# A change to a kernel

A Trainium2 kernel in raw Bass. Each change is traced through the code before it is run; then its result is given, and at the end why.

## The inputs

From the reference program:

~~~python
kernel_name = 'mk_flamingo_gated_d1_seqx_r8_9073a9'
~~~

The reference program's inputs, by name, type and shape:

~~~text
x: float32 [32, 64, 512]
ctx_4096: float32 [32, 64, 512]
g_xattn: float32 [1]
g_ffn: float32 [1]
L0_xattn_Wq: float32 [4096, 512]
L0_xattn_Wk: float32 [1024, 512]
L0_xattn_Wv: float32 [1024, 512]
L0_xattn_Wd: float32 [512, 4096]
L0_ffn_gate_w: float32 [1792, 512]
L0_ffn_gate_su: float32 [1792, 4]
L0_ffn_gate_sv: float32 [4, 512]
L0_ffn_up_w: float32 [1792, 512]
L0_ffn_up_su: float32 [1792, 4]
L0_ffn_up_sv: float32 [4, 512]
L0_ffn_down_w: float32 [512, 1792]
L0_ffn_down_su: float32 [512, 4]
L0_ffn_down_sv: float32 [4, 1792]
~~~

## The kernel

This version passes the check below. Parts that the changes do not touch are left out, as marked.

~~~python
from contextlib import ExitStack
import concourse.bass as bass
from concourse import mybir
F32 = mybir.dt.float32
F32R = mybir.dt.float32r
ALU = mybir.AluOpType
ACT = mybir.ActivationFunctionType
AX = mybir.AxisListType
ds = bass.ds
P = 128
B, S, D = 32, 64, 512
T = B * S
TT = T // P
KC = D // P
HKV, G, DK = 8, 4, 128
C = 256
NCH = T // C
CB = C // S
CT = C // P
NU = HKV * NCH
NORM = NU - NCH + 3
I = 1792
NJ = I // P
NP = 3 * NJ
FC = 512
NFC = T // FC
FT = FC // P
NIG = NJ // 2
R = 4
SCALE = float(DK) ** -0.5
MASKED = -3.0e38
EPS = 1e-5
def bass_flamingo_gated_block(nc, x, ctx_t, g_xattn, g_ffn, w1, wq, wd, wf, sf_l, sf_r, out):
    with ExitStack() as es:
        def sb(name, shape, dt=F32, stack=es):
            return stack.enter_context(nc.sbuf_tensor(name, shape, dt))
        def sem(name):
            return es.enter_context(nc.semaphore(name))
        kd = nc.dram_tensor("k_scratch", [HKV, NCH, P, C], F32).ap()
        vd = nc.dram_tensor("v_scratch", [HKV, NCH, P, CT, DK], F32).ap()
        ed = nc.dram_tensor("ffn_eff_scratch", [NP, P, D], F32).ap()
# ... lines 42 to 56 left out
        X = sb("X", [P, TT, D])
# ... lines 58 to 67 left out
            c_hi = [sb(f"c_hi{p}", [P, KC, C], F32R, one) for p in range(2)]
            c_lo = [sb(f"c_lo{p}", [P, KC, C], F32R, one) for p in range(2)]
            k_st = sb("k_st", [P, HKV, C], F32, one)
            v_st = sb("v_st", [P, 2, 4, CT, DK], F32, one)
        with ExitStack() as two:
            wq_hi = sb("wq_hi", [P, G, KC, DK], F32R, two)
            wq_lo = sb("wq_lo", [P, G, KC, DK], F32R, two)
            wq_raw = sb("wq_raw", [P, G, KC, DK], F32, two)
            k_sb = sb("k_sb", [P, C], F32, two)
            v_raw = sb("v_raw", [P, 2, CT, DK], F32, two)
            q_sb = sb("q_sb", [P, CB, G, S], F32, two)
            prob = sb("prob", [P, CB * G // 2, S], F32, two)
            wd_hi = sb("wd_hi", [P, 2, G, D], F32R, two)
            wd_lo = sb("wd_lo", [P, 2, G, D], F32R, two)
            wd_raw = sb("wd_raw", [P, G, D], F32, two)
            e_raw = sb("e_raw", [P, D], F32, two)
            e_eff = sb("e_eff", [P, D], F32, two)
            el_raw = sb("el_raw", [P, P], F32, two)
            er_raw = sb("er_raw", [P, D], F32, two)
            el = sb("el", [P, P], F32R, two)
            er = sb("er", [P, D], F32R, two)
            pt_hh = sb("pt_hh", [P, 2, CT, G * S], F32R, two)
            pt_lo = sb("pt_lo", [P, CT, G * S], F32R, two)
            v_hl = sb("v_hl", [P, 2, CT, DK], F32R, two)
            o_hi = sb("o_hi", [P, G, C], F32R, two)
            o_lo = sb("o_lo", [P, G, C], F32R, two)
        with ExitStack() as three:
            d_hi = [sb(f"d_hi{t}", [P, FC], F32R, three) for t in range(2)]
            d_lo = [sb(f"d_lo{t}", [P, FC], F32R, three) for t in range(2)]
            s_sb = [sb(f"s_sb{t}", [P, FC], F32, three) for t in range(2)]
            d_sb = [sb(f"d_sb{t}", [P, FC], F32, three) for t in range(2)]
            sb("over_attention", [P, 4, D], F32, three)
            sb("over_k_v_q_prob", [P, 9, C], F32, three)
            gu_hi = [sb(f"gu_hi{t}", [P, 2, KC, P], F32R, three) for t in range(2)]
            sb("over_wd_hi1", [P, G, D], F32, three)
            gu_lo = [sb(f"gu_lo{t}", [P, 2, KC, P], F32R, three) for t in range(2)]
            sb("over_wd_lo1", [P, G, D], F32, three)
            dn_hi = [sb(f"dn_hi{t}", [P, D], F32R, three) for t in range(2)]
            dn_lo = [sb(f"dn_lo{t}", [P, D], F32R, three) for t in range(2)]
            f_raw = [sb(f"f_raw{t}", [P, 3, D], F32, three) for t in range(1)]
            sb("over_attention_2", [P, 38, P], F32, three)
            f_raw.append(sb("f_raw1", [P, 3, D], F32, three))
        bank = [es.enter_context(nc.psum_tensor(f"bank{i}", [P, 512], F32)) for i in range(8)]
        d_x = sem("d_x")
        d_g = sem("d_g")
        W1_PARTS = [(0, 1), (1, 2)] + [(n, n + 2) for n in range(2, HKV + 2 * KC, 2)]
        d_w1 = [sem(f"d_w1_{n}") for n in range(len(W1_PARTS))]
        d_c0, a_c0, v_c0 = sem("d_c0"), sem("a_c0"), sem("v_c0")
        d_c = sem("d_c")
        d_ko = [sem(f"d_ko{n}") for n in range(4)]
        d_vo = [sem(f"d_vo{n}") for n in range(2)]
        d_k, d_v, d_wq, d_wd = sem("d_k"), sem("d_v"), sem("d_wq"), sem("d_wd")
# ... lines 120 to 127 left out
        a_tanh, a_w1, a_chi, a_k, a_xt = sem("a_tanh"), sem("a_w1"), sem("a_chi"), sem("a_k"), sem("a_xt")
        v_wk, v_wvh, v_wv, v_v = sem("v_wk"), sem("v_wvh"), sem("v_wv"), sem("v_v")
        v_bn, v_ln, v_eps, v_xn, v_xt = sem("v_bn"), sem("v_ln"), sem("v_eps"), sem("v_xn"), sem("v_xt")
        p_k, p_v, p_xt = sem("p_k"), sem("p_v"), sem("p_xt")
        p_q, p_s, p_pt, p_o, p_y, p_e = sem("p_q"), sem("p_s"), sem("p_pt"), sem("p_o"), sem("p_y"), sem("p_e")
        a_q, a_exp, a_pt, a_o, a_wq, a_wd = (sem("a_q"), sem("a_exp"), sem("a_pt"), sem("a_o"), sem("a_wq"),
                                             sem("a_wd"))
        v_add, v_max, v_sub, v_sum, v_inv, v_p = (sem("v_add"), sem("v_max"), sem("v_sub"), sem("v_sum"),
                                                  sem("v_inv"), sem("v_p"))
        v_o, v_y, v_e, v_lr = sem("v_o"), sem("v_y"), sem("v_e"), sem("v_lr")
        a_v, v_vl, v_pt = sem("a_v"), sem("v_vl"), sem("v_pt")
        p_g = [sem(f"p_g{t}") for t in range(2)]
        p_d, p_yf = sem("p_d"), sem("p_yf")
        a_s, a_d = sem("a_s"), sem("a_d")
        a_f = [sem(f"a_f{t}") for t in range(2)]
        v_m, v_d, v_yf = sem("v_m"), sem("v_d"), sem("v_yf")
        def w1_loaded(eng, n):
            eng.wait_ge(d_w1[n // 2 + 1 if n else 0], 16)
        def d_used(eng, u, t):
            eng.wait_ge(p_d if t == 0 else p_yf, u if t == 0 else FT * u)
        def f32(ap):
            return ap.bitcast(F32)
        def three_pass(eng, to, pairs, waits=()):
            terms = [t for (ah, al), (bh, bl) in pairs for t in ((ah, bh), (ah, bl), (al, bh))]
            for n, (a, b) in enumerate(terms):
                for pair, semaphore, value in waits:
                    if n == 3 * pair:
                        eng.wait_ge(semaphore, value)
                last = eng.matmul(to, a, b, start=(n == 0), stop=(n == len(terms) - 1))
            return last
        def ln_stats(v, tile, m):
            if not (isinstance(m, int) and m == 0):
                v.wait_ge(v_xn, 2 * m)
            for p in range(2):
                v.bn_stats(bn[:, p, :], X[:, ds(tile + p, 1), :].rearrange("p a d -> p (a d)")).then_inc(v_bn, 1)
            v.wait_ge(v_bn, 2 * m + 2)
            v.tensor_tensor(mean[:, :], bn[:, :, 1], bn[:, :, 4], ALU.add).then_inc(v_ln, 1)
            v.tensor_tensor(half_gap[:, :], bn[:, :, 1], bn[:, :, 4], ALU.subtract).then_inc(v_ln, 1)
            v.tensor_tensor(veps[:, :], bn[:, :, 2], bn[:, :, 5], ALU.add).then_inc(v_ln, 1)
            v.wait_ge(v_ln, 6 * m + 3)
            v.tensor_scalar(mean[:, :], mean[:, :], 0.5, None, ALU.mult).then_inc(v_ln, 1)
            v.scalar_tensor_tensor(half_gap[:, :], half_gap[:, :], 0.25, half_gap[:, :], ALU.mult,
                                   ALU.mult).then_inc(v_ln, 1)
            v.tensor_scalar(veps[:, :], veps[:, :], 1.0 / D, EPS, ALU.mult, ALU.add).then_inc(v_ln, 1)
            v.wait_ge(v_ln, 6 * m + 6)
            v.tensor_tensor(veps[:, :], veps[:, :], half_gap[:, :], ALU.add).then_inc(v_eps, 1)
        def ln_pow(g, m):
            g.wait_ge(v_eps, m + 1)
            g.tensor_tensor(rstd[:, :], veps[:, :], neg_half[:, :], ALU.pow).then_inc(g_pow, 1)
        def ln_apply(v, tile, m):
            if not (isinstance(m, int) and m == 0):
                v.wait_ge(p_xt, 2 * m)
            v.wait_ge(g_pow, m + 1)
            for p in range(2):
                v.tensor_scalar(xn[:, p, :], X[:, ds(tile + p, 1), :].rearrange("p a d -> p (a d)"),
                                mean[:, p:p + 1], rstd[:, p:p + 1], ALU.subtract, ALU.mult).then_inc(v_xn, 1)
        def ln_transpose(t, n, p, bk, lag):
            if not (isinstance(n, int) and n < lag):
                t.wait_ge(v_xt, n - lag + 1)
            t.wait_ge(v_xn, n + 1)
            for k in range(KC):
                last = t.transpose(bk[:, k * P:(k + 1) * P], xn[:, p, k * P:(k + 1) * P], ident[:, :])
            last.then_inc(p_xt, 1)
        def ln_hi(a, tile, n, bk):
            a.wait_ge(p_xt, n + 1)
            a.activation(xt_hi[:, :, ds(tile * P, P)], bk[:, :].rearrange("p (k t) -> p k t", k=KC),
                         ACT.Copy).then_inc(a_xt, 1)
        def ln_lo(v, tile, n, bk):
            v.wait_ge(a_xt, n + 1)
            v.tensor_tensor(xt_lo[:, :, ds(tile * P, P)], bk[:, :].rearrange("p (k t) -> p k t", k=KC),
                            f32(xt_hi[:, :, ds(tile * P, P)]), ALU.subtract).then_inc(v_xt, 1)
        block = es.enter_context(nc.Block())
        @block.sync
        def _(sp):
            def load_c(c):
                sp.wait_ge(a_chi, c)
                sp.wait_ge(c_split, c)
                sp.dma_start(c_raw[:, :, :], ctx_t[ds(c, 1)].rearrange("a p k t -> (a p) k t")).then_inc(d_c, 16)
            def store_k(c):
                for n in range(4):
                    sp.wait_ge(a_k, 4 * c + n + 1)
                    sp.dma_start(kd.rearrange("h c p t -> c p h t")[ds(c, 1)].rearrange("a p h t -> (a p) h t")
                                 [:, 2 * n:2 * n + 2, :],
                                 k_st[:, 2 * n:2 * n + 2, :]).then_inc(d_ko[n], 16)
            def store_v(c):
                for n in range(2):
                    sp.wait_ge(v_v, 4 * c + 2 * n + 2)
                    sp.dma_start(vd.rearrange("h c p t d -> c p h (t d)")[ds(c, 1)]
                                 .rearrange("a p h n -> (a p) h n")[:, 4 * n:4 * n + 4, :],
                                 v_st[:, n, :, :, :].rearrange("p h t d -> p h (t d)")).then_inc(d_vo[n], 16)
            def load_w1(part):
                i, j = W1_PARTS[part]
                sp.dma_start(w1_raw[:, i:j, :], w1[i:j].rearrange("n p d -> p n d")).then_inc(d_w1[part], 16)
# ... lines 221 to 236 left out
                load_c(c + 2)
                store_k(c)
                store_v(c)
            store_k(NCH - 2)
            store_v(NCH - 2)
            def load_k(u):
                sp.dma_start(k_sb[:, :], kd.rearrange("h c p t -> (h c) p t")[ds(u, 1)]
                             .rearrange("a p t -> (a p) t")).then_inc(d_k, 16)
            def load_v(u):
                for copy in range(2):
                    sp.dma_start(v_raw[copy * S:(copy + 1) * S, :, :, :].rearrange("p b t d -> p b (t d)"),
                                 vd.rearrange("h c (b p) t d -> (h c) p b (t d)", b=2)[ds(u, 1)]
                                 .rearrange("a p b n -> (a p) b n")).then_inc(d_v, 16)
            def load_e(m):
                sp.dma_start(e_raw[:, :], wf[ds(m, 1)].rearrange("a p d -> (a p) d")).then_inc(d_e, 16)
            def load_lr(m):
                sp.dma_start(el_raw[:, :], sf_l[ds(m, 1)].rearrange("a p d -> (a p) d")).then_inc(d_lr, 16)
                sp.dma_start(er_raw[:, :], sf_r[ds(m, 1)].rearrange("a p d -> (a p) d")).then_inc(d_lr, 16)
            for n in range(4):
                sp.wait_ge(d_ko[n], 16 * (NCH - 1))
            for n in range(2):
                sp.wait_ge(d_vo[n], 16 * (NCH - 1))
            sp.wait_ge(p_k, 4 * NCH)
            load_k(0)
            load_v(0)
            store_k(NCH - 1)
            store_v(NCH - 1)
            sp.wait_ge(p_v, 4 * NCH)
            load_lr(0)
            load_e(0)
            def unit_dmas(i, e_now, e_next):
                sp.wait_ge(v_vl, 2 * i + 2)
                load_v(i + 1)
                sp.wait_ge(p_s, i + 1)
                load_k(i + 1)
                if e_next:
                    sp.wait_ge(v_lr, 5 * i + 5)
                    load_lr(i + 1)
                if e_now:
                    sp.wait_ge(v_e, i + 1)
                    sp.dma_start(ed[ds(i, 1)].rearrange("a p d -> (a p) d"), e_eff[:, :]).then_inc(d_eo, 16)
                if e_next:
                    load_e(i + 1)
            for n in range(4):
                sp.wait_ge(d_ko[n], 16 * NCH)
            for n in range(2):
                sp.wait_ge(d_vo[n], 16 * NCH)
            with sp.Fori(0, NP - 1) as i:
                unit_dmas(i, True, True)
            unit_dmas(NP - 1, True, False)
            def load_f(ig, t):
                sp.dma_start(f_raw[t][:, :, :], ed.rearrange("(j n) p d -> j p n d", n=3)[ds(2 * ig + t, 1)]
                             .rearrange("a p n d -> (a p) n d")).then_inc(d_f[t], 16)
            sp.wait_ge(d_eo, 16 * NP)
            for t in range(2):
                load_f(0, t)
            with sp.Fori(NP, NU - 1) as i:
                unit_dmas(i, False, False)
            with sp.Fori(1, NIG) as ig:
                for t in range(2):
                    sp.wait_ge(g_f[t], 3 * ig)
                    load_f(ig, t)
            with sp.Fori(0, NFC - 1) as c:
                sp.wait_ge(v_yf, FT * ((NIG - 1) * NFC + c + 1))
                sp.dma_start(out[ds(FT * c, FT)].rearrange("n p d -> p n d"),
                             X[:, ds(FT * c, FT), :]).then_inc(d_out, 16)
            for n in range(TT - FT, TT):
                sp.wait_ge(v_yf, FT * (NIG - 1) * NFC + n + 1)
# ... lines 305 to 307 left out
        def _(pe):
            pe.wait_ge(g_const, 6)
            def keys(c, p, first):
# ... lines 311 to 313 left out
                for h in range(HKV):
# ... lines 315 to 323 left out
                    if h % 2:
                        last.then_inc(p_k, 1)
            def values(c, p, first):
                for n in range(4):
                    half, t = n // 2, n % 2
                    if first and t == 0:
                        pe.wait_ge(v_wv, 4 * (half + 1))
                    if not (first and n < 2):
                        pe.wait_ge(v_v, 4 * c + n - 1)
                    three_pass(pe, bank[2 + t][:, :],
                               [((c_hi[p][:, k, t * P:(t + 1) * P], c_lo[p][:, k, t * P:(t + 1) * P]),
                                 (wv_hi[:, half, k, :], wv_lo[:, half, k, :])) for k in range(KC)]).then_inc(p_v, 1)
            def transposes(m):
                for p in range(2):
                    ln_transpose(pe, 2 * m + p, p, bank[4 + p], 2)
# ... lines 339 to 342 left out
            def chunk(c, q):
                keys(c, q, False)
                transposes(c - 2)
                values(c, q, False)
# ... lines 347 to 351 left out
            def queries(u):
                at = ds((u % NCH) * C, C)
                if isinstance(u, int):
                    pe.wait_ge(a_xt, 2 * u + 2)
                    pe.wait_ge(v_xt, 2 * u + 2)
                for e in range(G):
                    if e % 2 == 0 and not (isinstance(u, int) and u == 0):
                        pe.wait_ge(a_q, 2 * u + e // 2 - 1)
                    pe.wait_ge(g_wq, 4 * (u // NCH) + e + 1)
                    last = three_pass(pe, bank[e // 2][:, (e % 2) * C:(e % 2 + 1) * C],
                                      [((wq_hi[:, e, k, :], wq_lo[:, e, k, :]), (xt_hi[:, k, at], xt_lo[:, k, at]))
                                       for k in range(KC)])
                    if e % 2:
                        last.then_inc(p_q, 1)
            def effective(m):
                pe.wait_ge(v_lr, 5 * m + 5)
                if not (isinstance(m, int) and m == 0):
                    pe.wait_ge(v_e, m)
                pe.matmul(bank[3][:, :], el[:, :], er[:, :], start=True, stop=True).then_inc(p_e, 1)
            def prob_transposes(u):
                pe.wait_ge(v_p, u + 1)
                for s in range(4):
                    last = pe.transpose(bank[2][:, s * P:(s + 1) * P],
                                        prob[:, 2 * s:2 * s + 2, :].rearrange("p b k -> p (b k)"), ident[:, :])
                last.then_inc(p_pt, 1)
            def output(u, t):
                if t == 0:
                    pe.wait_ge(a_o, 2 * u + 2)
                    pe.wait_ge(v_o, 2 * u + 2)
                    pe.wait_ge(g_wd, 4 * (u // NCH) + 4)
                par = (u // NCH) % 2
                if not (isinstance(u, int) and u == 0):
                    pe.wait_ge(v_y, 2 * u + t - 1)
                three_pass(pe, bank[6 + t][:, :],
                           [((o_hi[:, e, t * P:(t + 1) * P], o_lo[:, e, t * P:(t + 1) * P]),
                             (wd_hi[:, ds(par, 1), e, :].rearrange("p a d -> p (a d)"),
                              wd_lo[:, ds(par, 1), e, :].rearrange("p a d -> p (a d)"))) for e in range(G)]
                           ).then_inc(p_y, 1)
            def weighted_values(u):
                pe.wait_ge(a_pt, 4 * u + 4)
                pe.wait_ge(v_pt, 2 * u + 2)
                pe.wait_ge(v_vl, 2 * u + 2)
                if not (isinstance(u, int) and u == 0):
                    pe.wait_ge(v_o, 2 * u)
                for t in range(CT):
                    for b in range(2):
                        pe.matmul(bank[4 + b][:, t * 256:(t + 1) * 256], v_hl[:, b, t, :], pt_hh[:, b, t, :],
                                  start=True, stop=False)
                    for b in range(2):
                        last = pe.matmul(bank[4 + b][:, t * 256:(t + 1) * 256], v_hl[b * S:(b + 1) * S, b, t, :],
                                         pt_lo[b * S:(b + 1) * S, t, :], start=False, stop=True)
                last.then_inc(p_o, 1)
            def scores(u):
                pe.wait_ge(a_q, 2 * u + 2)
                pe.wait_ge(d_k, 16 * (u + 1))
                if not (isinstance(u, int) and u == 0):
                    pe.wait_ge(v_pt, 2 * u)
                for t in range(CT):
                    for e in range(2):
                        for b in range(2):
                            n = (t * 2 + e) * 2 + b
                            cb = 2 * t + b
                            last = pe.matmul(bank[2][:, n * S:(n + 1) * S],
                                             q_sb[:, cb, 2 * e:2 * e + 2, :].rearrange("p e s -> p (e s)"),
                                             k_sb[:, cb * S:(cb + 1) * S], start=True, stop=True)
                last.then_inc(p_s, 1)
            def gate_or_up(ig, c, t, n):
                u = NFC * ig + c
                if isinstance(ig, int) and ig == 0:
                    pe.wait_ge(a_xt, TT + FT * (c + 1))
                    pe.wait_ge(v_xt, TT + FT * (c + 1))
                pe.wait_ge(g_f[t], 3 * ig + 2)
                if not (isinstance(u, int) and u == 0):
                    pe.wait_ge(v_m, 2 * u + t - 1)
                at = ds(c * FC, FC)
                return three_pass(pe, bank[2 * t + n][:, :],
                                  [((gu_hi[t][:, n, k, :], gu_lo[t][:, n, k, :]), (xt_hi[:, k, at], xt_lo[:, k, at]))
                                   for k in range(KC)])
            def gate_up(ig, c, t):
                gate_or_up(ig, c, t, 0)
                gate_or_up(ig, c, t, 1).then_inc(p_g[t], 1)
            def step(i, with_e=False, norm_of=None):
                if isinstance(i, int) and i == NU:
                    pe.wait_ge(a_q, 2 * NU)
                    gate_up(0, 0, 0)
                elif not (isinstance(i, int) and i == 2):
                    queries(i)
                output(i - 2, 0)
                if norm_of is not None:
                    ln_transpose(pe, 2 * norm_of + TT, 0, bank[3], 1)
                prob_transposes(i - 1)
                output(i - 2, 1)
                if norm_of is not None:
                    ln_transpose(pe, 2 * norm_of + TT + 1, 1, bank[3], 1)
                if with_e:
                    effective(i - 1)
                weighted_values(i - 1)
                if not (isinstance(i, int) and i >= NU):
                    scores(i)
            pe.wait_ge(a_k, 4 * NCH)
            queries(0)
            transposes(NCH - 2)
            pe.wait_ge(v_v, 4 * NCH)
            scores(0)
            queries(1)
            transposes(NCH - 1)
            prob_transposes(0)
            queries(2)
            effective(0)
            weighted_values(0)
            scores(1)
            step(2, True)
            pe.wait_ge(a_xt, TT)
            pe.wait_ge(v_xt, TT)
            with pe.Fori(3, NP + 1) as i:
                step(i, True)
            with pe.Fori(NP + 1, NORM) as i:
                step(i)
            with pe.Fori(NORM, NU) as i:
                step(i, norm_of=i - NORM)
            step(NU, norm_of=NU - NORM)
            pe.wait_ge(v_pt, 2 * NU)
            gate_or_up(0, 0, 1, 0)
            for t in range(CT):
                output(NU - 1, t)
                ln_transpose(pe, 2 * TT - 4 + t, t, bank[3], 1)
            gate_up(0, 1, 0)
            pe.wait_ge(v_o, 2 * NU)
            transposes(TT - 1)
            pe.wait_ge(v_xt, 2 * TT - 2)
            gate_or_up(0, 0, 1, 1).then_inc(p_g[1], 1)
            def down(ig, c, t):
# ... lines 484 to 486 left out
                for n in range(FT):
# ... lines 488 to 492 left out
                    if t == 1:
                        last.then_inc(p_yf, 1)
                if t == 0:
                    last.then_inc(p_d, 1)
            pe.wait_ge(v_y, 2 * NU)
            pe.wait_ge(v_xt, 2 * TT)
            down(0, 0, 0)
            down(0, 0, 1)
# ... lines 501 to 519 left out
        def _(a):
            def chi(c, p):
                a.wait_ge(d_c, 16 * (c + 1))
                if not (isinstance(c, int) and c < 2):
                    a.wait_ge(p_v, 4 * (c - 1))
                a.activation(c_hi[p][:, :, :], c_raw[:, :, :], ACT.Copy).then_inc(a_chi, 1)
            def keys_out(c, first):
                for n in range(4):
                    a.wait_ge(p_k, 4 * c + n + 1)
                    if not first:
                        a.wait_ge(d_ko[n], 16 * c)
                    a.activation(k_st[:, 2 * n:2 * n + 2, :],
                                 bank[n % 2][:, :].rearrange("p (h t) -> p h t", h=2), ACT.Copy).then_inc(a_k, 1)
            a.wait_ge(d_c0, 16)
            a.activation(c_hi[0][:, :2, :], c_raw[:, :2, :], ACT.Copy).then_inc(a_c0, 1)
            for n in range(HKV):
                if n == 1:
                    a.wait_ge(d_c, 16)
                    a.activation(c_hi[0][:, 2:, :], c_raw[:, 2:, :], ACT.Copy).then_inc(a_chi, 1)
                w1_loaded(a, n)
                a.activation(wk_hi[:, n, :, :].rearrange("p k d -> p (k d)"), w1_raw[:, n, :],
                             ACT.Copy).then_inc(a_w1, 1)
            chi(1, 1)
            keys_out(0, True)
# ... lines 544 to 547 left out
            def norm_hi(m):
                for p in range(2):
                    ln_hi(a, 2 * m + p, 2 * m + p, bank[4 + p])
            def chunk(c, q, last):
                if not last:
                    chi(c + 1, 1 - q)
                keys_out(c, False)
                norm_hi(c - 2)
# ... lines 556 to 562 left out
            def split_queries(h):
                a.wait_ge(d_wq, 16 * (h + 1))
                if not (isinstance(h, int) and h == 0):
                    a.wait_ge(p_q, 2 * NCH * h)
                for e in range(G):
                    a.activation(wq_hi[:, e, :, :].rearrange("p k d -> p (k d)"),
                                 wq_raw[:, e, :, :].rearrange("p k d -> p (k d)"), ACT.Copy).then_inc(a_wq, 1)
            def split_output(h):
                a.wait_ge(d_wd, 16 * (h + 1))
                for e in range(G):
                    a.activation(wd_hi[:, ds(h % 2, 1), e, :].rearrange("p a d -> p (a d)"), wd_raw[:, e, :],
                                 ACT.Copy).then_inc(a_wd, 1)
            def queries_out(u):
                if not (isinstance(u, int) and u == 0):
                    a.wait_ge(p_s, u)
                for n in range(2):
                    a.wait_ge(p_q, 2 * u + n + 1)
                    a.activation(q_sb[:, :, 2 * n:2 * n + 2, :].rearrange("p b e s -> p e b s"),
                                 bank[n][:, :].rearrange("p (e b s) -> p e b s", e=2, b=CB),
                                 ACT.Copy).then_inc(a_q, 1)
            def exponentials(u):
                a.wait_ge(v_sub, u + 1)
                a.activation(prob[:, :, :], prob[:, :, :], ACT.Exp, scale=SCALE).then_inc(a_exp, 1)
            def probs_hi(u):
                a.wait_ge(p_pt, u + 1)
                if not (isinstance(u, int) and u == 0):
                    a.wait_ge(p_o, u)
                for b in range(2):
                    a.activation(pt_hh[b * S:(b + 1) * S, b, :, :].rearrange("p t k -> p (t k)"),
                                 bank[2][b * S:(b + 1) * S, :], ACT.Copy).then_inc(a_pt, 1)
                for b in range(2):
                    a.wait_ge(a_pt, 4 * u + b + 1)
                    a.activation(pt_hh[(1 - b) * S:(2 - b) * S, b, :, :], f32(pt_hh[b * S:(b + 1) * S, b, :, :]),
                                 ACT.Copy).then_inc(a_pt, 1)
            def values_hi(u):
                a.wait_ge(d_v, 32 * (u + 1))
                if not (isinstance(u, int) and u == 0):
                    a.wait_ge(p_o, u)
                a.activation(v_hl[:, :, :, :], v_raw[:, :, :, :], ACT.Copy).then_inc(a_v, 1)
            def out_hi(u):
                if not (isinstance(u, int) and u == 0):
                    a.wait_ge(p_y, 2 * u)
                a.wait_ge(p_o, u + 1)
                for b in range(2):
                    a.activation(o_hi[:, :, :].rearrange("p e (t b s) -> p b t e s", t=CT, b=2)[:, b],
                                 bank[4 + b][:, :].rearrange("p (t e s) -> p t e s", t=CT, e=G),
                                 ACT.Copy).then_inc(a_o, 1)
            def split_gu(ig, t):
                a.wait_ge(d_f[t], 16 * (ig + 1))
                if not (isinstance(ig, int) and ig == 0):
                    a.wait_ge(p_g[t], NFC * ig)
                for n in range(2):
                    a.activation(gu_hi[t][:, n, :, :].rearrange("p k d -> p (k d)"), f_raw[t][:, n, :],
                                 ACT.Copy).then_inc(a_f[t], 1)
            def split_dn(ig, t):
                if not (isinstance(ig, int) and ig == 0):
                    d_used(a, NFC * ig, t)
                a.activation(dn_hi[t][:, :], f_raw[t][:, 2, :], ACT.Copy).then_inc(a_f[t], 1)
            def silu_and_hi(u, t):
                a.wait_ge(p_g[t], u + 1)
                if not (isinstance(u, int) and u == 0):
                    a.wait_ge(v_m, 2 * u + t - 1)
                a.activation(s_sb[t][:, :], bank[2 * t][:, :], ACT.Silu).then_inc(a_s, 1)
                a.wait_ge(v_m, 2 * u + t + 1)
                if not (isinstance(u, int) and u == 0):
                    d_used(a, u, t)
                a.activation(d_hi[t][:, :], d_sb[t][:, :], ACT.Copy).then_inc(a_d, 1)
            a.wait_ge(p_k, 4 * NCH)
            split_queries(0)
            queries_out(0)
            norm_hi(NCH - 2)
            exponentials(0)
            queries_out(1)
            norm_hi(NCH - 1)
            for n in range(4):
                a.wait_ge(d_ko[n], 16 * NCH)
            for n in range(2):
                a.wait_ge(d_vo[n], 16 * NCH)
            values_hi(0)
            def step(q, norm_of=None, norm_before=True):
                probs_hi(q - 2)
                if isinstance(q, int) and q == 2:
                    split_output(0)
                if norm_of is not None and norm_before:
                    ln_hi(a, 2 * norm_of - 1, 2 * norm_of - 1 + TT, bank[3])
                out_hi(q - 2)
                if not (isinstance(q, int) and q > NU):
                    values_hi(q - 1)
                    exponentials(q - 1)
                if not (isinstance(q, int) and q >= NU):
                    queries_out(q)
                if isinstance(q, int) and q > NU:
                    silu_and_hi(0, 0)
                if norm_of is not None:
                    ln_hi(a, 2 * norm_of, 2 * norm_of + TT, bank[3])
            step(2)
            with a.Fori(3, NCH) as c:
# ... lines 660 to 682 left out
            ln_hi(a, TT - 3, 2 * TT - 3, bank[3])
            def group(ig, first, last):
                for c in (0, None, NFC - 1):
                    if c is None:
# ... lines 687 to 699 left out
            def norm_hi_last():
                for p in range(2):
                    ln_hi(a, TT - 2 + p, 2 * TT - 2 + p, bank[4 + p])
# ... lines 703 to 707 left out
        def _(v):
# ... lines 709 to 711 left out
            def c0_lo(half):
                at = slice(2 * half, 2 * half + 2)
                v.wait_ge(a_chi if half else a_c0, 1)
                v.tensor_tensor(c_lo[0][:, at, :], c_raw[:, at, :], f32(c_hi[0][:, at, :]),
                                ALU.subtract).then_inc(c_split if half else v_c0, 1)
            c0_lo(0)
            for n in range(HKV):
# ... lines 719 to 721 left out
                v.tensor_tensor(wk_lo[:, n, :, :].rearrange("p k d -> p (k d)"), w1_raw[:, n, :],
                                f32(wk_hi[:, n, :, :]).rearrange("p k d -> p (k d)"),
                                ALU.subtract).then_inc(v_wk, 1)
            for n in range(2 * KC):
                half, k = n // KC, n % KC
# ... lines 727 to 729 left out
                v.tensor_tensor(wv_lo[:, half, k, :], w1_raw[:, HKV + n, :], f32(wv_hi[:, half, k, :]),
                                ALU.subtract).then_inc(v_wv, 1)
            def values_out(c, first):
                for n in range(4):
                    half, t = n // 2, n % 2
                    v.wait_ge(p_v, 4 * c + n + 1)
                    if not first:
                        v.wait_ge(d_vo[half], 16 * c)
                    v.tensor_copy(v_st[:, half, :, t, :], bank[2 + t][:, :].rearrange("p (h d) -> p h d", h=4))\
                     .then_inc(v_v, 1)
            def norm(tile, m):
                ln_stats(v, tile, m)
                ln_apply(v, tile, m)
            def norm_lo(m):
                for p in range(2):
                    ln_lo(v, 2 * m + p, 2 * m + p, bank[4 + p])
# ... lines 746 to 756 left out
            def masked_minus_max(u):
# ... lines 758 to 766 left out
                v.tensor_tensor(prob[:, :, :], prob[:, :, :],
                                row_max[:, :].rearrange("p (n o) -> p n o", o=1).broadcast_to(rows),
                                ALU.subtract).then_inc(v_sub, 1)
            def normalised(u):
                v.wait_ge(a_exp, u + 1)
                v.tensor_reduce(row_sum[:, :], prob[:, :, :], AX.X, ALU.add).then_inc(v_sum, 1)
                v.wait_ge(v_sum, u + 1)
                v.reciprocal(row_inv[:, :], row_sum[:, :]).then_inc(v_inv, 1)
                v.wait_ge(v_inv, u + 1)
                v.tensor_tensor(prob[:, :, :], prob[:, :, :],
                                row_inv[:, :].rearrange("p (n o) -> p n o", o=1).broadcast_to(rows),
                                ALU.mult).then_inc(v_p, 1)
            def effective(m):
                v.wait_ge(p_e, m + 1)
                v.wait_ge(d_e, 16 * (m + 1))
                if not (isinstance(m, int) and m == 0):
                    v.wait_ge(d_eo, 16 * m)
                v.tensor_tensor(e_eff[:, :], bank[3][:, :], e_raw[:, :], ALU.mult).then_inc(v_e, 1)
            def split_lr(m):
                v.wait_ge(d_lr, 32 * (m + 1))
                if not (isinstance(m, int) and m == 0):
                    v.wait_ge(p_e, m)
                v.tensor_copy(el[:, :], el_raw[:, :]).then_inc(v_lr, 1)
                v.tensor_copy(er[:, :], er_raw[:, :]).then_inc(v_lr, 1)
                v.wait_ge(v_lr, 5 * m + 2)
                for to, raw, at in ((el, el_raw, slice(64, 128)), (er, er_raw, slice(32, 64)),
                                    (er, er_raw, slice(96, 128))):
                    v.tensor_tensor(to[at, :], raw[at, :], f32(to[at, :]), ALU.subtract).then_inc(v_lr, 1)
            def probs_lo(u):
                if not (isinstance(u, int) and u == 0):
                    v.wait_ge(p_o, u)
                for b in range(2):
                    v.wait_ge(a_pt, 4 * u + b + 1)
                    at = slice(b * S, (b + 1) * S)
                    v.tensor_tensor(pt_lo[at, :, :].rearrange("p t k -> p (t k)"), bank[2][at, :],
                                    f32(pt_hh[at, b, :, :]).rearrange("p t k -> p (t k)"),
                                    ALU.subtract).then_inc(v_pt, 1)
            def values_lo(u):
                v.wait_ge(a_v, u + 1)
                for b in range(2):
                    at = slice((1 - b) * S, (2 - b) * S)
                    v.tensor_tensor(v_hl[at, b, :, :], v_raw[at, b, :, :], f32(v_hl[at, b, :, :]),
                                    ALU.subtract).then_inc(v_vl, 1)
            def out_lo(u):
                if not (isinstance(u, int) and u == 0):
                    v.wait_ge(p_y, 2 * u)
                for b in range(2):
                    v.wait_ge(a_o, 2 * u + b + 1)
                    part = [o[:, :, :].rearrange("p e (t b s) -> p b t e s", t=CT, b=2)[:, b] for o in (o_lo, o_hi)]
                    v.tensor_tensor(part[0], bank[4 + b][:, :].rearrange("p (t e s) -> p t e s", t=CT, e=G),
                                    f32(part[1]), ALU.subtract).then_inc(v_o, 1)
            def add_to_x(u, t):
                v.wait_ge(p_y, 2 * u + t + 1)
                at = X[:, ds(CT * (u % NCH) + t, 1), :].rearrange("p a d -> p (a d)")
                v.scalar_tensor_tensor(at, bank[6 + t][:, :], tg[:, 0:1], at, ALU.mult, ALU.add).then_inc(v_y, 1)
            def step(i, with_e=False, norm_of=None, stats_of=None):
                masked_minus_max(i - 1)
                if norm_of is not None:
                    ln_apply(v, 2 * norm_of, norm_of + NCH)
                normalised(i - 1)
                if with_e:
                    split_lr(i - 1)
                add_to_x(i - 2, 0)
                if norm_of is not None:
                    ln_lo(v, 2 * norm_of, 2 * norm_of + TT, bank[3])
                probs_lo(i - 1)
                add_to_x(i - 2, 1)
                if with_e:
                    effective(i - 1)
                if norm_of is not None:
                    ln_lo(v, 2 * norm_of + 1, 2 * norm_of + 1 + TT, bank[3])
                out_lo(i - 1)
                if not (isinstance(i, int) and i >= NU):
                    values_lo(i)
                if stats_of is not None:
                    v.wait_ge(v_y, 2 * (i - 1))
                    ln_stats(v, 2 * stats_of, stats_of + NCH)
            v.wait_ge(a_tanh, 1)
            masked_minus_max(0)
            ln_apply(v, 2 * (NCH - 1), NCH - 1)
            normalised(0)
            split_lr(0)
            norm_lo(NCH - 1)
            values_lo(0)
            probs_lo(0)
            effective(0)
            out_lo(0)
            values_lo(1)
            with v.Fori(2, NP + 1) as i:
                step(i, True)
            with v.Fori(NP + 1, NORM - 1) as i:
                step(i)
            step(NORM - 1, stats_of=0)
            with v.Fori(NORM, NU) as i:
                step(i, norm_of=i - NORM, stats_of=i - NORM + 1)
            step(NU, norm_of=NU - NORM, stats_of=NU - NORM + 1)
            def product(u, t):
                first = isinstance(u, int) and u == 0
                v.wait_ge(a_s, 2 * u + t + 1)
                if not first:
                    v.wait_ge(v_d, 2 * u + t - 1)
                v.tensor_tensor(d_sb[t][:, :], bank[2 * t + 1][:, :], s_sb[t][:, :], ALU.mult).then_inc(v_m, 1)
                v.wait_ge(a_d, 2 * u + t + 1)
                if not first:
                    d_used(v, u, t)
                v.tensor_tensor(d_lo[t][:, :], d_sb[t][:, :], f32(d_hi[t][:, :]), ALU.subtract).then_inc(v_d, 1)
            def add_ffn(u):
                for n in range(FT):
                    v.wait_ge(p_yf, FT * u + n + 1)
                    at = X[:, ds(FT * (u % NFC) + n, 1), :].rearrange("p a d -> p (a d)")
                    v.scalar_tensor_tensor(at, bank[4 + n][:, :], tg[:, 1:2], at, ALU.mult, ALU.add).then_inc(v_yf, 1)
            ln_apply(v, TT - 4, 2 * NCH - 2)
            product(0, 0)
            for t in range(2):
                add_to_x(NU - 1, t)
                ln_lo(v, TT - 4 + t, 2 * TT - 4 + t, bank[3])
            v.wait_ge(v_y, 2 * NU)
            norm(TT - 2, 2 * NCH - 1)
            for p in range(2):
# ... lines 886 to 893 left out
        def _(g):
# ... lines 895 to 902 left out
            def clo(c, p):
                g.wait_ge(a_chi, c + 1)
                g.tensor_tensor(c_lo[p][:, :, :], c_raw[:, :, :], f32(c_hi[p][:, :, :]),
                                ALU.subtract).then_inc(c_split, 1)
            clo(1, 1)
            clo(2, 0)
# ... lines 909 to 915 left out
            def load_queries(h):
                g.dma_start(wq_raw[:, :, :, :].rearrange("p e k d -> p (e k d)"),
                            wq[ds(h, 1)].rearrange("a p n -> (a p) n")).then_inc(d_wq, 16)
            def load_output(h):
                g.dma_start(wd_raw[:, :, :].rearrange("p e d -> p (e d)"),
                            wd[ds(h, 1)].rearrange("a p n -> (a p) n")).then_inc(d_wd, 16)
            def queries_lo(h):
                for e in range(G):
                    g.wait_ge(a_wq, 4 * h + e + 1)
                    g.tensor_tensor(wq_lo[:, e, :, :], wq_raw[:, e, :, :], f32(wq_hi[:, e, :, :]),
                                    ALU.subtract).then_inc(g_wq, 1)
            def output_lo(h):
                for e in range(G):
                    g.wait_ge(a_wd, 4 * h + e + 1)
                    g.tensor_tensor(wd_lo[:, ds(h % 2, 1), e, :].rearrange("p a d -> p (a d)"), wd_raw[:, e, :],
                                    f32(wd_hi[:, ds(h % 2, 1), e, :]).rearrange("p a d -> p (a d)"),
                                    ALU.subtract).then_inc(g_wd, 1)
# ... lines 933 to 948 left out
            def ffn_lo(ig):
                for t in range(2):
                    for n in range(2):
                        g.wait_ge(a_f[t], 3 * ig + n + 1)
                        g.tensor_tensor(gu_lo[t][:, n, :, :].rearrange("p k d -> p (k d)"), f_raw[t][:, n, :],
                                        f32(gu_hi[t][:, n, :, :]).rearrange("p k d -> p (k d)"),
                                        ALU.subtract).then_inc(g_f[t], 1)
                for t in range(2):
                    g.wait_ge(a_f[t], 3 * ig + 3)
                    g.tensor_tensor(dn_lo[t][:, :], f_raw[t][:, 2, :], f32(dn_hi[t][:, :]),
                                    ALU.subtract).then_inc(g_f[t], 1)
# ... lines 960 to 964 left out
def kernel(**inputs):
# ... lines 966 to 995 left out
    args = [nc.dram_tensor(f"in_{k}", v.shape, F32, kind="ExternalInput").ap() for k, v in arrays.items()]
    out = nc.dram_tensor("out", [TT, P, D], F32, kind="ExternalOutput").ap()
# ... lines 998 to 1001 left out
~~~

## The check

Each version is built for the chip and then run in the instruction-level simulator with its race detector on. The run must end, and the outputs must be finite and agree with the reference within bounds. A version can fail by a data race, a semaphore race, a deadlock, NaN or inf, wrong values, a read of memory that it has not written, or a refusal by the build. The simulator fills memory that was never written with NaN and refuses most reads of bytes that still belong to an earlier tile. The race detector takes semaphore waits and drains, with what follows from them, as order. Queue order serves between TensorE's matmuls and transposes, except in the row-tile case below; on another engine it does not order a compute instruction's write after an earlier compute instruction's read, whatever the distance. It also counts as data races, when nothing orders them, two engines on one PSUM bank and 32-partition quadrant, reads included; two matmuls from different row tiles of one tiling mode into one bank and quadrant; and two Pool instructions in which different Q7 cores both read or both write the same 16 partitions, the cores being counted from each operand's start partition. A wait on an engine's compute instruction covers its earlier compute instructions. Most reads of SBUF or PSUM bytes last written under another tensor's name are refused, padding included.

## Change 1, to the kernel above

~~~diff
--- before.py
+++ after.py
@@ -74,7 +74,7 @@
             wq_lo = sb("wq_lo", [P, G, KC, DK], F32R, two)
             wq_raw = sb("wq_raw", [P, G, KC, DK], F32, two)
             k_sb = sb("k_sb", [P, C], F32, two)
-            v_raw = sb("v_raw", [P, 2, CT, DK], F32, two)
+            v_sb = sb("v_sb", [P, CT, DK], F32, two)
             q_sb = sb("q_sb", [P, CB, G, S], F32, two)
             prob = sb("prob", [P, CB * G // 2, S], F32, two)
             wd_hi = sb("wd_hi", [P, 2, G, D], F32R, two)
@@ -86,9 +86,7 @@
             er_raw = sb("er_raw", [P, D], F32, two)
             el = sb("el", [P, P], F32R, two)
             er = sb("er", [P, D], F32R, two)
-            pt_hh = sb("pt_hh", [P, 2, CT, G * S], F32R, two)
-            pt_lo = sb("pt_lo", [P, CT, G * S], F32R, two)
-            v_hl = sb("v_hl", [P, 2, CT, DK], F32R, two)
+            pt = sb("pt", [P, CT, G * S], F32, two)
             o_hi = sb("o_hi", [P, G, C], F32R, two)
             o_lo = sb("o_lo", [P, G, C], F32R, two)
         with ExitStack() as three:
@@ -97,7 +95,7 @@
             s_sb = [sb(f"s_sb{t}", [P, FC], F32, three) for t in range(2)]
             d_sb = [sb(f"d_sb{t}", [P, FC], F32, three) for t in range(2)]
             sb("over_attention", [P, 4, D], F32, three)
-            sb("over_k_v_q_prob", [P, 9, C], F32, three)
+            sb("over_k_v_q_prob", [P, 8, C], F32, three)
             gu_hi = [sb(f"gu_hi{t}", [P, 2, KC, P], F32R, three) for t in range(2)]
             sb("over_wd_hi1", [P, G, D], F32, three)
             gu_lo = [sb(f"gu_lo{t}", [P, 2, KC, P], F32R, three) for t in range(2)]
@@ -105,7 +103,7 @@
             dn_hi = [sb(f"dn_hi{t}", [P, D], F32R, three) for t in range(2)]
             dn_lo = [sb(f"dn_lo{t}", [P, D], F32R, three) for t in range(2)]
             f_raw = [sb(f"f_raw{t}", [P, 3, D], F32, three) for t in range(1)]
-            sb("over_attention_2", [P, 38, P], F32, three)
+            sb("over_attention_2", [P, 30, P], F32, three)
             f_raw.append(sb("f_raw1", [P, 3, D], F32, three))
         bank = [es.enter_context(nc.psum_tensor(f"bank{i}", [P, 512], F32)) for i in range(8)]
         d_x = sem("d_x")
@@ -135,7 +133,6 @@
         v_add, v_max, v_sub, v_sum, v_inv, v_p = (sem("v_add"), sem("v_max"), sem("v_sub"), sem("v_sum"),
                                                   sem("v_inv"), sem("v_p"))
         v_o, v_y, v_e, v_lr = sem("v_o"), sem("v_y"), sem("v_e"), sem("v_lr")
-        a_v, v_vl, v_pt = sem("a_v"), sem("v_vl"), sem("v_pt")
         p_g = [sem(f"p_g{t}") for t in range(2)]
         p_d, p_yf = sem("p_d"), sem("p_yf")
         a_s, a_d = sem("a_s"), sem("a_d")
@@ -243,10 +240,9 @@
                 sp.dma_start(k_sb[:, :], kd.rearrange("h c p t -> (h c) p t")[ds(u, 1)]
                              .rearrange("a p t -> (a p) t")).then_inc(d_k, 16)
             def load_v(u):
-                for copy in range(2):
-                    sp.dma_start(v_raw[copy * S:(copy + 1) * S, :, :, :].rearrange("p b t d -> p b (t d)"),
-                                 vd.rearrange("h c (b p) t d -> (h c) p b (t d)", b=2)[ds(u, 1)]
-                                 .rearrange("a p b n -> (a p) b n")).then_inc(d_v, 16)
+                sp.dma_start(v_sb[:, :, :].rearrange("p t d -> p (t d)"),
+                             vd.rearrange("h c p t d -> (h c) p (t d)")[ds(u, 1)]
+                             .rearrange("a p n -> (a p) n")).then_inc(d_v, 16)
             def load_e(m):
                 sp.dma_start(e_raw[:, :], wf[ds(m, 1)].rearrange("a p d -> (a p) d")).then_inc(d_e, 16)
             def load_lr(m):
@@ -265,10 +261,11 @@
             load_lr(0)
             load_e(0)
             def unit_dmas(i, e_now, e_next):
-                sp.wait_ge(v_vl, 2 * i + 2)
-                load_v(i + 1)
                 sp.wait_ge(p_s, i + 1)
                 load_k(i + 1)
+                if not (isinstance(i, int) and i == 0):
+                    sp.wait_ge(p_o, i)
+                    load_v(i)
                 if e_next:
                     sp.wait_ge(v_lr, 5 * i + 5)
                     load_lr(i + 1)
@@ -281,7 +278,8 @@
                 sp.wait_ge(d_ko[n], 16 * NCH)
             for n in range(2):
                 sp.wait_ge(d_vo[n], 16 * NCH)
-            with sp.Fori(0, NP - 1) as i:
+            unit_dmas(0, True, True)
+            with sp.Fori(1, NP - 1) as i:
                 unit_dmas(i, True, True)
             unit_dmas(NP - 1, True, False)
             def load_f(ig, t):
@@ -292,6 +290,8 @@
                 load_f(0, t)
             with sp.Fori(NP, NU - 1) as i:
                 unit_dmas(i, False, False)
+            sp.wait_ge(p_o, NU - 1)
+            load_v(NU - 1)
             with sp.Fori(1, NIG) as ig:
                 for t in range(2):
                     sp.wait_ge(g_f[t], 3 * ig)
@@ -388,24 +388,21 @@
                               wd_lo[:, ds(par, 1), e, :].rearrange("p a d -> p (a d)"))) for e in range(G)]
                            ).then_inc(p_y, 1)
             def weighted_values(u):
-                pe.wait_ge(a_pt, 4 * u + 4)
-                pe.wait_ge(v_pt, 2 * u + 2)
-                pe.wait_ge(v_vl, 2 * u + 2)
+                pe.wait_ge(a_pt, u + 1)
+                pe.wait_ge(d_v, 16 * (u + 1))
                 if not (isinstance(u, int) and u == 0):
                     pe.wait_ge(v_o, 2 * u)
                 for t in range(CT):
                     for b in range(2):
-                        pe.matmul(bank[4 + b][:, t * 256:(t + 1) * 256], v_hl[:, b, t, :], pt_hh[:, b, t, :],
-                                  start=True, stop=False)
-                    for b in range(2):
-                        last = pe.matmul(bank[4 + b][:, t * 256:(t + 1) * 256], v_hl[b * S:(b + 1) * S, b, t, :],
-                                         pt_lo[b * S:(b + 1) * S, t, :], start=False, stop=True)
+                        at = slice(b * S, (b + 1) * S)
+                        last = pe.matmul(bank[4 + b][:, t * 256:(t + 1) * 256], v_sb[at, t, :], pt[at, t, :],
+                                         start=True, stop=True)
                 last.then_inc(p_o, 1)
             def scores(u):
                 pe.wait_ge(a_q, 2 * u + 2)
                 pe.wait_ge(d_k, 16 * (u + 1))
                 if not (isinstance(u, int) and u == 0):
-                    pe.wait_ge(v_pt, 2 * u)
+                    pe.wait_ge(a_pt, u)
                 for t in range(CT):
                     for e in range(2):
                         for b in range(2):
@@ -470,7 +467,7 @@
             with pe.Fori(NORM, NU) as i:
                 step(i, norm_of=i - NORM)
             step(NU, norm_of=NU - NORM)
-            pe.wait_ge(v_pt, 2 * NU)
+            pe.wait_ge(a_pt, NU)
             gate_or_up(0, 0, 1, 0)
             for t in range(CT):
                 output(NU - 1, t)
@@ -587,18 +584,7 @@
                 a.wait_ge(p_pt, u + 1)
                 if not (isinstance(u, int) and u == 0):
                     a.wait_ge(p_o, u)
-                for b in range(2):
-                    a.activation(pt_hh[b * S:(b + 1) * S, b, :, :].rearrange("p t k -> p (t k)"),
-                                 bank[2][b * S:(b + 1) * S, :], ACT.Copy).then_inc(a_pt, 1)
-                for b in range(2):
-                    a.wait_ge(a_pt, 4 * u + b + 1)
-                    a.activation(pt_hh[(1 - b) * S:(2 - b) * S, b, :, :], f32(pt_hh[b * S:(b + 1) * S, b, :, :]),
-                                 ACT.Copy).then_inc(a_pt, 1)
-            def values_hi(u):
-                a.wait_ge(d_v, 32 * (u + 1))
-                if not (isinstance(u, int) and u == 0):
-                    a.wait_ge(p_o, u)
-                a.activation(v_hl[:, :, :, :], v_raw[:, :, :, :], ACT.Copy).then_inc(a_v, 1)
+                a.activation(pt[:, :, :].rearrange("p t k -> p (t k)"), bank[2][:, :], ACT.Copy).then_inc(a_pt, 1)
             def out_hi(u):
                 if not (isinstance(u, int) and u == 0):
                     a.wait_ge(p_y, 2 * u)
@@ -638,7 +624,6 @@
                 a.wait_ge(d_ko[n], 16 * NCH)
             for n in range(2):
                 a.wait_ge(d_vo[n], 16 * NCH)
-            values_hi(0)
             def step(q, norm_of=None, norm_before=True):
                 probs_hi(q - 2)
                 if isinstance(q, int) and q == 2:
@@ -647,7 +632,6 @@
                     ln_hi(a, 2 * norm_of - 1, 2 * norm_of - 1 + TT, bank[3])
                 out_hi(q - 2)
                 if not (isinstance(q, int) and q > NU):
-                    values_hi(q - 1)
                     exponentials(q - 1)
                 if not (isinstance(q, int) and q >= NU):
                     queries_out(q)
@@ -792,21 +776,6 @@
                 for to, raw, at in ((el, el_raw, slice(64, 128)), (er, er_raw, slice(32, 64)),
                                     (er, er_raw, slice(96, 128))):
                     v.tensor_tensor(to[at, :], raw[at, :], f32(to[at, :]), ALU.subtract).then_inc(v_lr, 1)
-            def probs_lo(u):
-                if not (isinstance(u, int) and u == 0):
-                    v.wait_ge(p_o, u)
-                for b in range(2):
-                    v.wait_ge(a_pt, 4 * u + b + 1)
-                    at = slice(b * S, (b + 1) * S)
-                    v.tensor_tensor(pt_lo[at, :, :].rearrange("p t k -> p (t k)"), bank[2][at, :],
-                                    f32(pt_hh[at, b, :, :]).rearrange("p t k -> p (t k)"),
-                                    ALU.subtract).then_inc(v_pt, 1)
-            def values_lo(u):
-                v.wait_ge(a_v, u + 1)
-                for b in range(2):
-                    at = slice((1 - b) * S, (2 - b) * S)
-                    v.tensor_tensor(v_hl[at, b, :, :], v_raw[at, b, :, :], f32(v_hl[at, b, :, :]),
-                                    ALU.subtract).then_inc(v_vl, 1)
             def out_lo(u):
                 if not (isinstance(u, int) and u == 0):
                     v.wait_ge(p_y, 2 * u)
@@ -829,15 +798,12 @@
                 add_to_x(i - 2, 0)
                 if norm_of is not None:
                     ln_lo(v, 2 * norm_of, 2 * norm_of + TT, bank[3])
-                probs_lo(i - 1)
                 add_to_x(i - 2, 1)
                 if with_e:
                     effective(i - 1)
                 if norm_of is not None:
                     ln_lo(v, 2 * norm_of + 1, 2 * norm_of + 1 + TT, bank[3])
                 out_lo(i - 1)
-                if not (isinstance(i, int) and i >= NU):
-                    values_lo(i)
                 if stats_of is not None:
                     v.wait_ge(v_y, 2 * (i - 1))
                     ln_stats(v, 2 * stats_of, stats_of + NCH)
@@ -847,11 +813,8 @@
             normalised(0)
             split_lr(0)
             norm_lo(NCH - 1)
-            values_lo(0)
-            probs_lo(0)
             effective(0)
             out_lo(0)
-            values_lo(1)
             with v.Fori(2, NP + 1) as i:
                 step(i, True)
             with v.Fori(NP + 1, NORM - 1) as i:
~~~

### Trace

1. The hunks, in order. Constants: NCH = 8, TT = 16, CT = 2, NU = 64, NP = 42.
- Stack `two`: `v_raw` (2048 B) becomes `v_sb` [128, 2, 128] fp32 (1024 B).
- Stack `two`: `pt_hh`, `pt_lo`, `v_hl` (8192 B) become `pt` [128, 2, 256] fp32 (2048 B).
- Stack `three`: `over_k_v_q_prob` 9 to 8 rows; `over_attention_2` 38 to 30 rows.
- Semaphores `a_v`, `v_vl`, `v_pt` removed.
- `load_v`: one DMA, `d_v` +16.
- `unit_dmas`: `load_v(i)` behind `p_o >= i`; unit 0 peeled; `load_v(63)` added after the loop.
- `weighted_values`: waits `a_pt >= u+1`, `d_v >= 16(u+1)`; four single matmuls into banks 4 and 5.
- `scores` and the tail wait on `a_pt` in place of `v_pt`.
- `probs_hi`: one copy from bank 2 to `pt`; `values_hi` and its calls removed.
- VectorE: `probs_lo`, `values_lo` and their calls removed.

2. Does stack `three` still overlay stack `two` as before? New offsets in `two`, in bytes: `k_sb` 24576, `v_sb` 25600, `q_sb` 26624, `prob` 30720, `wd_hi` 32768, `wd_lo` 49152, `wd_raw` 65536, `e_raw` 73728, `el` 80384, `er` 80896, `pt` 82944, `o_hi` 84992, `o_lo` 89088, end 93184. In `three`: `gu_hi` 32768, `gu_lo` 49152, `dn_hi` 65536, `f_raw0` 73728 to 79872, filler 15360 B, `f_raw1` 95232. Each live tensor lands on the partner it had, and `f_raw1` starts 2048 B past `o_lo`. Both stacks shrink. Part of stack `one` is left out, so its overlay under the shifted tensors cannot be formed.

3. Are the new operands and values right? `v_sb[at, t, :]` and `pt[at, t, :]` are fp32 SBUF, both starting at partition 0 or 64 with 64 rows; the output is 128 partitions by 256 columns, half a bank. `prob_transposes` puts block `s = 2t+e` in columns `s*128`, with partitions `(b k)`, so `pt` is `[b k][t][256]`. `v_sb` holds token rows of tile `t`, batch `b` on partitions `64b` onward. The contraction pairs matching keys. `load_v` writes all of `v_sb` and the copy writes all of `pt` under those names before `d_v` and `a_pt` release the reads.

4. Do the two row tiles share a bank? Row tile 0 (`b = 0`) writes only bank 4, row tile 64 only bank 5. The `start=True` of `t = 1` clears written-bits of the bank; the Trainium skill, "PSUM — Partial Sum Buffer", says data is kept, and nothing accumulates here. Columns 0 to 255 survive.

5. Do the `d_v` counts and the reuse of `v_sb` hold? Loads: `load_v(0)` in the prologue, units 1 to 62, then `load_v(63)`: 64 loads, `d_v` ends at 1024 = 16·64. `load_v(1)` waits `p_o >= 1`, `load_v(30)` waits `p_o >= 30`, `load_v(63)` waits `p_o >= 63`: each follows the matmuls that read the previous values, and those followed `d_v >= 16i`. One load is in flight at a time, so the wait has one way to be met. A cycle? Unit i needs `scores(i)` and `weighted_values(i-1)`, both ahead of `weighted_values(i)` on TensorE. `effective(i)` needs `load_lr(i)`, issued in unit i−1. No cycle forms.

6. Bank 2 and `pt`. `probs_hi(q-2)` runs for q = 2 to 65 by the printed conditions on `q`, with the loop lines left out: `a_pt` reaches 64. `scores(1)` waits `a_pt >= 1`, `scores(63)` waits 63, the tail waits 64 before `gate_or_up(0, 0, 1, 0)` writes bank 2. ScalarE is now the only reader of the transposed probabilities. The rewrite of `pt` keeps `a.wait_ge(p_o, u)`, which closes that side.

7. Which waits leave with the removed blocks? TensorE loses `v_pt >= 2u+2` and `v_vl >= 2u+2`. The sync queue loses `v_vl`. ScalarE loses `d_v` and one `p_o`; VectorE loses `p_o`, `a_pt`, `a_v`. For u ≥ 1 the last VectorE reader of banks 4 and 5 is `out_lo(u-1)`, and `pe.wait_ge(v_o, 2 * u)` stays: u = 1 waits 2, u = 63 waits 126. `out_lo` follows `a_o`, so `out_hi` is covered too. For u = 0 that wait is skipped.

8. Who uses banks 4 and 5 just before `weighted_values(0)`? `transposes(7)` writes them with n = 14 and 15. ScalarE reads them in `norm_hi(7)`. VectorE reads them in `norm_lo(7)`: `ln_lo` does `tensor_tensor(xt_lo..., bk[:, :]..., subtract).then_inc(v_xt, 1)`, taking `v_xt` to 15 and 16. VectorE's prologue order is `normalised(0)`, `split_lr(0)`, `norm_lo(NCH - 1)`, then formerly `values_lo(0)`, `probs_lo(0)`. The old waits `v_vl >= 2` and `v_pt >= 2` therefore covered both `ln_lo` reads.

9. Does another wait cover them now? TensorE's waits up to the first write:
- `transposes(7)`: `v_xt >= n-lag+1`, that is 13 and 14; short of 15 and 16. `v_xn >= 16` comes from `ln_apply`, before `normalised(0)`.
- `prob_transposes(0)`: `v_p >= 1`, from `normalised(0)`, ahead of `norm_lo(7)`.
- `queries(2)`: `a_xt >= 6`, `v_xt >= 6`, `a_q >= 3` and 4, `g_wq` up to 4. `a_q` 4 is `queries_out(1)`, ahead of `norm_hi(7)`.
- `effective(0)`: `v_lr >= 5`, from `split_lr(0)`, the block just ahead of `norm_lo(7)`.
- `weighted_values(0)`: `d_v >= 16`, issued long before; `a_pt >= 1`.

The copy behind `a_pt` follows `norm_hi(7)`, so ScalarE's reads are covered. Its own waits are `p_pt >= 1`, `d_ko` and `d_vo` at 128; the latest VectorE event behind these is `v_p = 1`. The wait `pe.wait_ge(v_xt, TT)` stands after `step(2, True)`, too late. The matmuls into `bank[4]` and `bank[5]` are thus unordered with VectorE's reads of the same banks, on all four quadrants. The Trainium skill, "PSUM — Partial Sum Buffer", counts a TensorE write and a VectorE read on one bank and quadrant as a collision.

10. The remaining losses. `load_f(0, 0)` overwrites `e_raw` to part of `er_raw`; it follows `v_e >= 42`, which VectorE raises after `split_lr(41)`, and `d_eo >= 672`. `output` keeps `v_y` for banks 6 and 7; `effective` and `ln_transpose` keep `v_e` and `v_xt` for bank 3. ScalarE's `d_ko` and `d_vo` waits remain ahead of `probs_hi(0)` and `out_hi(0)`. `exponentials` still waits on `v_sub`. The waits of `masked_minus_max` are left out; its printed line is unchanged.

11. Weighing. Counts, layout, operands and values close, and no cycle appears. One fault stands: the write of `weighted_values(0)` into banks 4 and 5 has no semaphore chain from `norm_lo(7)`. The missing order is the same on every schedule and is met at the first attention unit, before any output is compared. Wrong `xt_lo` values would come only later and only on some schedules. The build is expected to accept the kernel and the race detector to report a data race on bank 4 or 5.

Verdict before the run: it fails with a data race (chance of passing: 4 in 100).

### Result

The version failed with a data race.

~~~text
PsumBankConflict: PSUM bank conflict (core 0): PE WRITE(bank4) and the earlier DVE READ(bank4) both use PSUM bank 4, partitions 0-31, and nothing orders them: the earlier instruction is DVE instruction #174 and engine PE is only synchronized with DVE instructions through #173.
Prior Instruction I-4035 : DVE TensorTensor wait:S[a_xt]>=15 out=[dt.float32r@xt_lo_set+1792:[[8192, 128], [2048, 4], [1, 128]]] in=[dt.float32@bank4_set:[[512, 128], [1, 512]], dt.float32@xt_hi_set+1792:[[8192, 128], [2048, 4], [1, 128]]] op=AluOpType.subtract  update:S[v_xt]++1
Current Instruction I-1565 :  PE Matmult wait:S[d_v]>=16 out=[dt.float32@bank4_set:[[512, 128], [1, 256]]] in=[dt.float32@pt_set:[[512, 64], [1, 256]], dt.float32@v_sb_set:[[256, 64], [1, 128]]] start_tensor_calc=True stop_tensor_calc=True tile_size=(64, 128) tile_position=(0, 0) 
~~~

## Trying a fix

Steps 8 and 9 found this fault: DVE instruction #174, behind a_xt >= 15, is norm_lo(7)'s first read of bank 4, and the PE write is weighted_values(0), whose knowledge stops at #173. The repair can supply v_xt >= 16, which covers bank 5 too.

~~~diff
--- before.py
+++ after.py
@@ -456,4 +456,5 @@
             queries(2)
             effective(0)
+            pe.wait_ge(v_xt, TT)
             weighted_values(0)
             scores(1)
~~~

The added wait puts both `ln_lo` reads before the first write of either bank. It closes no cycle: these reads need `a_xt` 15 and 16, whose producers need only `transposes(7)`, issued earlier. Later units keep `v_o >= 2u`. ScalarE's `out_hi(0)` also gains the order through `p_o`. The remaining risk is the shifted overlay on stack `one`, partly left out, or a numeric bound; neither shows a fault in the printed lines. Chance of passing: 88 in 100.

The patched version passed the check.

The pass confirms that `v_xt >= 16` closes the race on banks 4 and 5; the patched version was not run on a chip. The patch cures the fault and keeps the whole change; it gives up only a start on bank 4 before bank 5's read. The forecast's "need only `transposes(7)`" is false: on ScalarE `exponentials(0)` and `queries_out(1)` come first, with `v_sub`, `p_s` and `p_q` waits, all met by earlier work. `pe.wait_ge(v_xt, TT)` after `step(2, True)` now adds nothing.

## Why change 1 failed

The rule is the check's and that of the Trainium skill, "PSUM — Partial Sum Buffer": accesses of two engines to one bank and quadrant must be ordered, by semaphore waits or drains and what follows from them. In the passing kernel `pe.wait_ge(v_pt, 2 * u + 2)` and `pe.wait_ge(v_vl, 2 * u + 2)` supplied it at u = 0, since VectorE raised both after `norm_lo(NCH - 1)`.

On a chip (not run) an overlap would raise `PSUM_COLLISION` or spoil `xt_lo`, by that page.

The trace in hindsight. Steps 7 to 9 decided it and hold: the lost waits with the skipped `v_o` wait at u = 0, the reader `norm_lo(7)`, and the lack of remaining cover. Step 7's list of lost waits leaves out ScalarE's own `a_pt` waits in `probs_hi`; they ordered only its reads of `pt_hh`, which are gone too. The message names bank 4 only; the patched version also covers step 9's bank 5. Step 6's count of 64 for `a_pt`, step 2's overlay on stack `one` and step 10's `masked_minus_max` rested on left-out lines. The pass of the patched version settles these for the simulator only.

To carry over. When a change removes a stage and its semaphores, check what each dropped wait also covered earlier on the raising engine's queue. Look first at the first trip, where the steady-state wait is skipped and the PSUM bank's last reader belongs to the previous phase.
